# A change to a kernel

A Trainium2 kernel in Tile for eight cores. Each change is traced through the code before it is run; then its result is given, and at the end why.

## The reference

~~~python
import numpy as np
import jax
import jax.numpy as jnp
def _softmax(x, axis=-1):
    return jax.nn.softmax(x, axis=axis)
def _gelu(x):
    return jax.nn.gelu(x, approximate=True)
def _silu(x):
    return jax.nn.silu(x)
def _sigmoid(x):
    return jax.nn.sigmoid(x)
def _layernorm(x, axis=-1, eps=1e-05):
    m = jnp.mean(x, axis=axis, keepdims=True)
    v = jnp.var(x, axis=axis, keepdims=True)
    return (x - m) / jnp.sqrt(v + eps)
def _scatter_add(tgt, idx, src, axis=0):
    return tgt.at[idx].add(src)
def _segment_sum(src, seg, n):
    return jax.ops.segment_sum(src, seg, n)
kernel_name = 'mk_flamingo_gated_d1_seqx_r4_2f8323'
def setup_float32(seed: int=0):
    np.random.seed(seed)
    _w = jnp.asarray
    def _rec_inputs():
        import jax
        import jax.numpy as jnp
        _rk = jax.random.key(0)
        x = -7.109e-05 + 0.9999 * jax.random.normal(jax.random.fold_in(_rk, 1), (16, 128, 1024), jnp.float32)
        _lenS = 128 - jax.random.randint(jax.random.fold_in(_rk, 7), (16,), 0, max(1, 128 // 4) + 1, jnp.int32)
        _lenS2 = 128 - jax.random.randint(jax.random.fold_in(_rk, 8), (16,), 0, max(1, 128 // 4) + 1, jnp.int32)
        _ctx_4096P = jax.random.normal(jax.random.fold_in(_rk, 11), (16, 16, 1024), jnp.float32)
        _ctx_4096c = jax.random.dirichlet(jax.random.fold_in(_rk, 511), 0.3 * jnp.ones((16,), jnp.float32), (16, 128))
        _ctx_4096t = jnp.einsum('bsk,bkd->bsd', _ctx_4096c, _ctx_4096P)
        _ctx_4096t = _ctx_4096t * jax.lax.rsqrt(jnp.mean(jnp.square(_ctx_4096t)) + 1e-12) * 0.953939
        ctx_4096 = -2.6191e-05 + 0.999952 * (_ctx_4096t + 0.3 * jax.random.normal(jax.random.fold_in(_rk, 611), (16, 128, 1024), jnp.float32))
        _g = jax.random.normal(jax.random.fold_in(_rk, 9001), (2, 1), jnp.float32)
        _g = jnp.sign(_g) * jnp.maximum(jnp.abs(_g), 1.0) + (_g == 0) * 1.0
        g_xattn = _g[0]
        g_ffn = _g[1]
        return (x, ctx_4096, g_xattn, g_ffn)
    x, ctx_4096, g_xattn, g_ffn = _rec_inputs()
    def _L0_xattn_setup():
        import jax, jax.numpy as jnp
        import numpy as np
        TEXT_DIM = 1024
        FEATURE_DIM = 1024
        def _xavier_uniform(key, shape):
            fan_in, fan_out = (shape[1], shape[0])
            limit = float(np.sqrt(6.0 / (fan_in + fan_out)))
            return jax.random.uniform(key, shape, jnp.float32, -limit, limit)
        key = jax.random.key(0)
        k1, k2, k3, k4 = jax.random.split(key, 4)
        text = jax.random.normal(k1, (8, 512, TEXT_DIM), jnp.float32)
        features = jax.random.normal(k2, (8, 144, FEATURE_DIM), jnp.float32)
        Wq = _xavier_uniform(k3, (FEATURE_DIM, TEXT_DIM))
        bq = jnp.zeros((FEATURE_DIM,), jnp.float32)
        Wk = _xavier_uniform(k4, (FEATURE_DIM, FEATURE_DIM))
        bk = jnp.zeros((FEATURE_DIM,), jnp.float32)
        return {'text': text, 'features': features, 'Wq': Wq, 'bq': bq, 'Wk': Wk, 'bk': bk}
    _L0_xattn_all = _L0_xattn_setup()
    _L0_xattn_in = {k: v for k, v in _L0_xattn_all.items() if k in ('Wq', 'bq', 'Wk', 'bk')}
    del _L0_xattn_all
    def _L0_ffn_setup():
        import jax, jax.numpy as jnp
        import numpy as np
        IN_F = 1024
        OUT_F = 1024
        RANK = 8
        NUM_EXPERTS = 64
        TOP_K = 16
        ROUTER_DIM = 16
        ALPHA = 32
        SCALING = ALPHA / TOP_K
        BOTTLENECK = NUM_EXPERTS * RANK
        key = jax.random.key(0)
        ks = jax.random.split(key, 5)
        x = jax.random.normal(ks[0], (4, 1024, IN_F), dtype=jnp.float32)
        bound_a = float(np.sqrt(6.0 / IN_F))
        A_w = jax.random.uniform(ks[1], (BOTTLENECK, IN_F), jnp.float32, -bound_a, bound_a)
        B_w = jax.random.normal(ks[2], (OUT_F, BOTTLENECK), dtype=jnp.float32) * 0.02
        Wq_w = jax.random.normal(ks[3], (ROUTER_DIM, IN_F), dtype=jnp.float32) * 0.02
        keys = jax.random.normal(ks[4], (NUM_EXPERTS, ROUTER_DIM), dtype=jnp.float32) * 0.01
        return {'x': x, 'A_w': A_w, 'B_w': B_w, 'Wq_w': Wq_w, 'keys': keys}
    _L0_ffn_all = _L0_ffn_setup()
    _L0_ffn_in = {k: v for k, v in _L0_ffn_all.items() if k in ('A_w', 'B_w', 'Wq_w', 'keys')}
    del _L0_ffn_all
    return {'x': x, 'ctx_4096': ctx_4096, 'g_xattn': g_xattn, 'g_ffn': g_ffn, 'L0_xattn_Wq': _L0_xattn_in['Wq'], 'L0_xattn_bq': _L0_xattn_in['bq'], 'L0_xattn_Wk': _L0_xattn_in['Wk'], 'L0_xattn_bk': _L0_xattn_in['bk'], 'L0_ffn_A_w': _L0_ffn_in['A_w'], 'L0_ffn_B_w': _L0_ffn_in['B_w'], 'L0_ffn_Wq_w': _L0_ffn_in['Wq_w'], 'L0_ffn_keys': _L0_ffn_in['keys']}
def reference_float32(x, ctx_4096, g_xattn, g_ffn, L0_xattn_Wq, L0_xattn_bq, L0_xattn_Wk, L0_xattn_bk, L0_ffn_A_w, L0_ffn_B_w, L0_ffn_Wq_w, L0_ffn_keys):
    import jax
    import jax.numpy as jnp
    def _L0_xattn_ref(text, features, Wq, bq, Wk, bk):
        import jax, jax.numpy as jnp
        import numpy as np
        TEXT_DIM = 1024
        FEATURE_DIM = 1024
        def _xavier_uniform(key, shape):
            fan_in, fan_out = (shape[1], shape[0])
            limit = float(np.sqrt(6.0 / (fan_in + fan_out)))
            return jax.random.uniform(key, shape, jnp.float32, -limit, limit)
        Q = jnp.einsum('btx,dx->btd', text, Wq) + bq
        K = jnp.einsum('bpx,dx->bpd', features, Wk) + bk
        scale = 1.0 / jnp.sqrt(jnp.asarray(K.shape[-1], K.dtype))
        scores = jnp.einsum('btd,bpd->btp', Q, K) * scale
        attn = jax.nn.softmax(scores, axis=-1)
        attended = jnp.einsum('btp,bpd->btd', attn, features)
        return attended
    def _L0_ffn_ref(x, A_w, B_w, Wq_w, keys):
        import jax, jax.numpy as jnp
        import numpy as np
        IN_F = 1024
        OUT_F = 1024
        RANK = 8
        NUM_EXPERTS = 64
        TOP_K = 16
        ROUTER_DIM = 16
        ALPHA = 32
        SCALING = ALPHA / TOP_K
        BOTTLENECK = NUM_EXPERTS * RANK
        q = jnp.einsum('bsd,rd->bsr', x, Wq_w)
        scores = jnp.einsum('bsr,er->bse', q, keys)
        top_vals, top_idx = jax.lax.top_k(scores, TOP_K)
        top_w = jax.nn.softmax(top_vals, axis=-1)
        gate = jnp.sum(jax.nn.one_hot(top_idx, NUM_EXPERTS, dtype=top_w.dtype) * top_w[..., None], axis=-2)
        z = jnp.einsum('bsd,nd->bsn', x, A_w)
        z = z.reshape(*z.shape[:-1], NUM_EXPERTS, RANK)
        z_gated = (z * gate[..., None]).reshape(*z.shape[:-2], BOTTLENECK)
        out = jnp.einsum('bsn,on->bso', z_gated, B_w) * SCALING
        return out
    x = x + jnp.tanh(g_xattn[0]) * _L0_xattn_ref(_layernorm(x, axis=-1), ctx_4096, L0_xattn_Wq, L0_xattn_bq, L0_xattn_Wk, L0_xattn_bk)
    x = x + jnp.tanh(g_ffn[0]) * _L0_ffn_ref(_layernorm(x, axis=-1), L0_ffn_A_w, L0_ffn_B_w, L0_ffn_Wq_w, L0_ffn_keys)
    return x
_drawn_inputs = setup_float32
def setup_float32(seed=0):
    import zlib
    import numpy as np
    out = dict(_drawn_inputs(seed))
    spreads = {'L0_xattn_bq': (0.0, 0.52), 'L0_xattn_bk': (0.0, 0.8)}
    factors = {}
    for name, (base, spread) in spreads.items():
        noise = np.random.default_rng([zlib.crc32(name.encode()), seed]).standard_normal(out[name].shape)
        drawn = base * np.exp(spread * noise) if base else spread * noise
        out[name] = jnp.asarray(drawn.astype(out[name].dtype))
    for name, factor in factors.items():
        out[name] = (out[name] * factor).astype(out[name].dtype)
    return out
def setup_inputs():
    return {k: jnp.asarray(v).astype(jnp.bfloat16) for k, v in setup_float32(0).items()}
def reference(**inputs):
    out = reference_float32(**{k: v.astype(jnp.float32) for k, v in inputs.items()})
    return jax.tree.map(lambda v: v.astype(jnp.bfloat16), out)
~~~

## The kernel

This version passes the check below.

~~~python
import concourse.bass as bass
from concourse import mybir
from concourse.libnrt import (
    PhysicalAddress,
    get_dma_mask_from_physical,
    logical_to_physical_core_id,
)
from concourse.masks import make_identity
BF = mybir.dt.bfloat16
F32 = mybir.dt.float32
AF = mybir.ActivationFunctionType
OP = mybir.AluOpType
AX = mybir.AxisListType
EPS = 1e-5
NEG = -3.0e38
ALL8 = ("core_a", "core_b", "hbm")
def input_shard_spec():
    return {
        "x": (ALL8, None, None),
        "ctx_4096": (ALL8, None, None),
        "L0_xattn_Wq": (None, ("core_a", "core_b")),
        "L0_xattn_Wk": (None, "hbm"),
        "L0_ffn_A_w": (ALL8, None),
        "L0_ffn_B_w": (ALL8, None),
    }
def _to_rank0(arm):
    rank = arm.logical % 8
    me = int(arm) % 128
    dst = logical_to_physical_core_id(arm.logical - rank, arm.node_id_4, trn_type="TRN2")
    pa = PhysicalAddress.from_phys(dst)
    return rank, pa, get_dma_mask_from_physical(me, dst)
def kernel(tc, ins, outs):
    nc = tc.nc
    x, ctx = ins["x"], ins["ctx_4096"]
    Wq, Wk = ins["L0_xattn_Wq"], ins["L0_xattn_Wk"]
    bq = ins["L0_xattn_bq"]
    A, B = ins["L0_ffn_A_w"], ins["L0_ffn_B_w"]
    Wr, keys = ins["L0_ffn_Wq_w"], ins["L0_ffn_keys"]
    gx, gf = ins["g_xattn"], ins["g_ffn"]
    out = outs[0]
    GROUPS = [list(range(8))]
    RUNS = [((1, 3), (3, 6), (6, 8)), ((1, 3), (3, 6), (6, 8)), ((1, 3), (3, 6), (6, 8)), ((1, 3), (3, 6), (6, 8))]
    with (
        tc.sbuf_pool(name="main", bufs=1) as sb,
        tc.sbuf_pool(name="work", bufs=2) as wk,
        tc.psum_pool(name="ps", bufs=4) as ps,
        tc.psum_pool(name="acc", bufs=1) as pacc,
    ):
        m_cols = (128, 128, 256)
        mall = [sb.tile([128, 8, 2 * n + n // 128], BF, name=f"mall{j}") for j, n in enumerate(m_cols)]
        wall_a = sb.tile([128, 8, 512], BF, name="wall_a")
        wall_b = sb.tile([128, 8, 512], BF, name="wall_b")
        gat = [
            [sb.tile([128, hi - lo, 512], BF, name=f"gat{p}_{lo}") for lo, hi in RUNS[p]] for p in range(4)
        ]
        wq_sb = sb.tile([128, 8, 256], BF, name="wq_sb")
        wk_sb = [sb.tile([128, 8, 256], BF, name=f"wk_sb{c}") for c in range(2)]
        bq_sb = sb.tile([128, 8], BF, name="bq_sb")
        xs = [sb.tile([128, 1024], BF, name=f"xs{b}") for b in range(2)]
        cs = [sb.tile([128, 1024], BF, name=f"cs{b}") for b in range(2)]
        a_sb = sb.tile([64, 1024], BF, name="a_sb")
        b_sb = sb.tile([128, 512], BF, name="b_sb")
        wr_sb = sb.tile([16, 1024], BF, name="wr_sb")
        key_sb = sb.tile([64, 16], BF, name="key_sb")
        g_sb = sb.tile([128, 2], BF, name="g_sb")
        wq_v = Wq.rearrange("(p k) c -> p k c", k=8)
        wk_v = Wk.rearrange("(p k) c -> p k c", k=8)
        k_lo, k_hi = slice(0, 4), slice(4, 8)
        nc.sync.dma_start(wk_sb[0][:, k_lo, :], wk_v[:, k_lo, 0:256])
        nc.scalar.dma_start(wq_sb[:, k_lo, :], wq_v[:, k_lo, :])
        nc.sync.dma_start(wk_sb[0][:, k_hi, :], wk_v[:, k_hi, 0:256])
        nc.scalar.dma_start(wq_sb[:, k_hi, :], wq_v[:, k_hi, :])
        nc.scalar.dma_start(bq_sb[:], bq.rearrange("(p k) -> p k", k=8))
        nc.sync.dma_start(xs[0][:], x[0])
        nc.sync.dma_start(wk_sb[1][:, k_lo, :], wk_v[:, k_lo, 256:512])
        nc.sync.dma_start(wk_sb[1][:, k_hi, :], wk_v[:, k_hi, 256:512])
        nc.sync.dma_start(xs[1][:], x[1])
        nc.scalar.preload_act_table_set("natural_log_exp_and_others")
        nc.sync.dma_start(wr_sb[:], Wr[:, :])
        nc.sync.dma_start(key_sb[:], keys[:, :])
        nc.sync.dma_start(g_sb[:, 0:1], gx[:].partition_broadcast(128))
        nc.sync.dma_start(g_sb[:, 1:2], gf[:].partition_broadcast(128))
        warm = sb.tile([128, 512], BF, name="warm")
        nc.vector.memset(warm[:], 0.0)
        eps_t = sb.tile([128, 1], F32, name="eps_t")
        nc.vector.memset(eps_t[:], EPS)
        ident = sb.tile([128, 128], BF, name="ident")
        make_identity(nc, ident[:])
        x2p = [[pacc.tile([128, 512], F32, name=f"x2_{b}{h}") for h in range(2)] for b in range(2)]
        with tc.collective(
            replica_groups=GROUPS,
            shared_outs=[t[:] for t in (*mall, wall_a, wall_b, *(t for g in gat for t in g))],
            sems=17,
        ) as cc:
            s_m, s_wa, s_wb = cc.sems[0:3], cc.sems[3], cc.sems[4]
            s_g = [cc.sems[5 + 3 * p : 8 + 3 * p] for p in range(4)]
            def clear_banks():
                for i in range(7):
                    b, h = divmod(i % 4, 2)
                    nc.tensor.matmul(x2p[b][h][:], warm[:, 0:128], warm[:], start=True, stop=True)
            def keep_warm(n):
                pw = ps.tile([128, 512], F32, name="pw", tag="ps")
                for _ in range(n):
                    nc.tensor.matmul(pw[:], warm[:, 0:128], warm[:], start=True, stop=True)
            def m_acc(c, i):
                return x2p[0][0][:, i * 256 : (i + 1) * 256] if c == 0 else x2p[1][i][:, 0:256]
            def m_mm(c, k0, k1):
                for k in range(k0, k1):
                    for i in range(2):
                        nc.tensor.matmul(
                            m_acc(c, i), wq_sb[:, k, i * 128 : (i + 1) * 128], wk_sb[c][:, k, :],
                            start=False, stop=(k == 7), skip_group_check=True,
                        )
            def m_send(j):
                c, n = (0, 128) if j < 2 else (1, 256)
                c0 = 128 * j if j < 2 else 0
                mine = sb.tile([128, 2 * n + n // 128], BF, name=f"mine{j}")
                pu = ps.tile([128, 2], F32, name=f"pu{j}", tag="ps")
                for y in range(n // 128):
                    for k in range(8):
                        nc.tensor.matmul(
                            pu[:, y : y + 1], wk_sb[c][:, k, c0 + y * 128 : c0 + (y + 1) * 128], bq_sb[:, k : k + 1],
                            start=(k == 0), stop=(k == 7),
                        )
                if c == 0:
                    nc.scalar.copy(
                        mine[:, 0:256].rearrange("p (i n) -> p i n", i=2),
                        x2p[0][0][:].rearrange("p (i n) -> p i n", i=2)[:, :, c0 : c0 + 128],
                    )
                else:
                    for i in range(2):
                        nc.scalar.copy(mine[:, i * 256 : (i + 1) * 256], m_acc(c, i))
                nc.scalar.mul(mine[:, 2 * n : 2 * n + n // 128], pu[:, 0 : n // 128], 1.0 / 32)
                inc = cc.remote_dma_broadcast_einops(mall[j][:], mine[:], remote_sem=s_m[j], repeat="R p f -> S p R f")
                cc.wait_inc(s_m[j], inc, acquire=[mall[j][:]])
            xnT = sb.tile([128, 8, 2, 128], BF, name="xnT")
            rstd1 = [sb.tile([128, 1], F32, name=f"rstd1_{b}") for b in range(2)]
            h1 = [sb.tile([128, 1], F32, name=f"hl_{b}") for b in range(2)]
            st1 = [sb.tile([128, 2, 6], F32, name=f"st{b}") for b in range(2)]
            mv1 = [sb.tile([128, 2], F32, name=f"mv{b}") for b in range(2)]
            xn = [sb.tile([128, 1024], BF, name=f"xn{b}") for b in range(2)]
            def ln1_stats(b, h):
                nc.vector.bn_stats(st1[b][:, h, :], xs[b][:, h * 512 : (h + 1) * 512])
            def ln1_rstd(b):
                nc.vector.bn_aggr(mv1[b][:], st1[b][:].rearrange("p a b -> p (a b)"))
                ln = wk.tile([128, 1], F32, name="ln")
                nc.scalar.activation(ln[:], mv1[b][:, 1:2], AF.Ln, bias=eps_t[:])
                nc.scalar.activation(rstd1[b][:], ln[:], AF.Exp, scale=-0.5)
                nc.scalar.mul(h1[b][:], ln[:], 0.5)
            def ln1_xn(b):
                nc.vector.tensor_scalar(xn[b][:], xs[b][:], mv1[b][:, 0:1], rstd1[b][:], OP.subtract, OP.mult)
            def xn_trans(b):
                px = [ps.tile([128, 4, 128], BF, name=f"px{j}", tag="ps") for j in range(2)]
                for k in range(8):
                    nc.tensor.transpose(px[k // 4][:, k % 4, :], xn[b][:, k * 128 : (k + 1) * 128], ident[:])
                nc.vector.tensor_copy(xnT[:, 0:4, b, :], px[0][:])
                (nc.vector.tensor_copy if b else nc.scalar.copy)(xnT[:, 4:8, b, :], px[1][:])
            wm_a = sb.tile([128, 512], BF, name="wm_a")
            wm_b = sb.tile([128, 512], BF, name="wm_b")
            asum = sb.tile([64, 1], F32, name="asum")
            ac = sb.tile([64, 1024], BF, name="ac")
            def a_sum():
                nc.scalar.activation(ac[:], a_sb[:], AF.Identity, accum_out=asum[:])
            def a_center():
                nc.vector.tensor_scalar(asum[:], asum[:], 1.0 / 1024, None, OP.mult)
                nc.vector.tensor_scalar(ac[:], a_sb[:], asum[:], None, OP.subtract)
            def a_share():
                pa = ps.tile([128, 8, 64], BF, name="pa", tag="ps")
                for k in range(8):
                    nc.tensor.transpose(pa[:, k, :], ac[:, k * 128 : (k + 1) * 128], ident[:64, :64])
                nc.vector.tensor_copy(wm_a[:], pa[:].rearrange("p k n -> p (k n)"))
                inc = cc.remote_dma_broadcast_einops(wall_a[:], wm_a[:], remote_sem=s_wa, repeat="R p f -> S p R f")
                cc.wait_inc(s_wa, inc, acquire=[wall_a[:]])
            def b_share():
                pb = ps.tile([128, 4, 128], BF, name="pb", tag="ps")
                for k in range(4):
                    nc.tensor.transpose(pb[:, k, :], b_sb[:, k * 128 : (k + 1) * 128], ident[:])
                nc.scalar.mul(wm_b[:], pb[:].rearrange("p k n -> p (k n)"), tg[:, 1:2])
            def b_send():
                inc = cc.remote_dma_broadcast_einops(wall_b[:], wm_b[:], remote_sem=s_wb, repeat="R p f -> S p R f")
                cc.wait_inc(s_wb, inc, acquire=[wall_b[:]])
            gT = sb.tile([128, 8, 256], BF, name="gT")
            uf = [sb.tile([128, 2, n // 128], F32, name=f"uf{j}") for j, n in enumerate(m_cols)]
            flip = [0]
            def g_tile(h, yy, b, act=None, bank=None):
                j, y2 = (yy, 0) if yy < 2 else (2, yy - 2)
                fresh = bank is not None
                if fresh:
                    c0 = 256 + h * 128
                    pg = x2p[1][bank][:, c0 : c0 + 128]
                else:
                    pg = ps.tile([128, 128], F32, name="pg", tag="ps")[:]
                for k in range(8):
                    ab, i = divmod(k, 2)
                    c0 = i * m_cols[j] + y2 * 128
                    nc.tensor.matmul(
                        pg, mall[j][:, ab * 2 + h, c0 : c0 + 128], xnT[:, k, b, :],
                        start=(k == 0 and not fresh), stop=(k == 7), skip_group_check=fresh,
                    )
                dst = gT[:, h * 4 + yy, b * 128 : (b + 1) * 128]
                flip[0] ^= 1
                if act is not None:
                    flip[0] = act
                if flip[0]:
                    nc.scalar.activation(dst, pg, AF.Identity, bias=uf[j][:, h, y2 : y2 + 1], scale=1.0 / 32)
                else:
                    nc.vector.tensor_scalar(dst, pg, 1.0 / 32, uf[j][:, h, y2 : y2 + 1], OP.mult, OP.add)
            T = [dict(), dict()]
            cT = sb.tile([128, 8, 2, 128], BF, name="cT")
            def c_trans(b):
                T[b]["pc"] = pc = [ps.tile([128, 4, 128], BF, name=f"pc{j}", tag="ps") for j in range(2)]
                for k in range(8):
                    nc.tensor.transpose(pc[k // 4][:, k % 4, :], cs[b][:, k * 128 : (k + 1) * 128], ident[:])
            def c_evac(b):
                nc.vector.tensor_copy(cT[:, 0:4, b, :], T[b]["pc"][0][:])
                nc.scalar.copy(cT[:, 4:8, b, :], T[b]["pc"][1][:])
            tg = sb.tile([128, 2], F32, name="tg")
            tgr = [sb.tile([128, 1], F32, name=f"tgr{b}") for b in range(2)]
            def gates():
                neg1 = sb.tile([128, 2], F32, name="neg1")
                nc.gpsimd.memset(neg1[:], -1.0)
                nc.gpsimd.tensor_scalar(tg[:], g_sb[:], 40.0, None, OP.min)
                nc.scalar.activation(tg[:], tg[:], AF.Exp, scale=2.0)
                nc.gpsimd.tensor_scalar(tg[:], tg[:], 1.0, None, OP.add)
                nc.gpsimd.tensor_tensor(tg[:], tg[:], neg1[:], OP.pow)
                nc.gpsimd.tensor_scalar(tg[:], tg[:], -2.0, 1.0, OP.mult, OP.add)
                for b in range(2):
                    nc.gpsimd.tensor_scalar(tgr[b][:], tg[:, 0:1], rstd1[b][:], None, OP.mult)
                nc.gpsimd.tensor_scalar(tg[:, 1:2], tg[:, 1:2], 2.0, None, OP.mult)
            rsum = sb.tile([16, 1], F32, name="rsum")
            wrc = sb.tile([16, 1024], BF, name="wrc")
            keyT = sb.tile([16, 64], BF, name="keyT")
            wrT = sb.tile([128, 8, 64], BF, name="wrT")
            def router_sum():
                nc.scalar.activation(wrc[:], wr_sb[:], AF.Identity, accum_out=rsum[:])
            def router_weights():
                nc.gpsimd.tensor_scalar(rsum[:], rsum[:], 1.0 / 1024, None, OP.mult)
                nc.gpsimd.tensor_scalar(wrc[:], wr_sb[:], rsum[:], None, OP.subtract)
            def router_keys():
                pk = ps.tile([16, 64], BF, name="pk", tag="ps")
                nc.tensor.transpose(pk[:], key_sb[:], ident[:64, :64])
                nc.vector.tensor_copy(keyT[:], pk[:])
            def router_weights_mm():
                pr = ps.tile([128, 8, 64], F32, name="pr", tag="ps")
                for k in range(8):
                    nc.tensor.matmul(pr[:, k, :], wrc[:, k * 128 : (k + 1) * 128], keyT[:], start=True, stop=True)
                nc.scalar.copy(wrT[:], pr[:])
            def scores(b):
                d = T[b]
                d["pS"] = pS = ps.tile([128, 128], F32, name="pS", tag="ps")
                for n, k in enumerate((0, 4, 1, 5, 2, 6, 3, 7)):
                    nc.tensor.matmul(
                        pS[:], gT[:, k, b * 128 : (b + 1) * 128], cT[:, k, b, :], start=(n == 0), stop=(n == 7)
                    )
            def row_max(b):
                T[b]["nmx"] = nmx = wk.tile([128, 1], F32, name="nmx")
                nc.vector.reduce_max(nmx[:], T[b]["pS"][:], axis=AX.X, negate=True)
            def softmax(b):
                d = T[b]
                nmx = d["nmx"]
                P = wk.tile([128, 128], BF, name="P")
                rs = wk.tile([128, 1], F32, name="rs")
                nc.scalar.activation(P[:], d["pS"][:], AF.Exp, bias=nmx[:], accum_out=rs[:])
                ri = wk.tile([128, 1], F32, name="ri")
                nc.vector.reciprocal(ri[:], rs[:])
                d["Pn"] = Pn = [wk.tile([128, 128], BF, name=f"Pn{j}") for j in range(2)]
                for j in (1, 0):
                    nc.vector.tensor_scalar(Pn[j][:], P[:], ri[:], tg[:, 0:1] if j else tgr[b][:], OP.mult, OP.mult)
            def x_part(b, h, eng):
                copy = nc.scalar.copy if eng == "act" else nc.vector.tensor_copy
                copy(x2p[b][h][:], xs[b][:, h * 512 : (h + 1) * 512])
            def p_trans(b):
                d = T[b]
                d["PT"] = PT = [wk.tile([128, 128], BF, name=f"PT{j}") for j in range(2)]
                for j in (1, 0):
                    pT = ps.tile([128, 128], BF, name="pT", tag="ps")
                    nc.tensor.transpose(pT[:], d["Pn"][j][:], ident[:])
                    nc.vector.tensor_copy(PT[j][:], pT[:])
            def y_mm(b, h):
                d = T[b]
                if not h:
                    d["yT"] = wk.tile([128, 8, 128], BF, name="yT")
                yT, hs = d["yT"], slice(h * 4, h * 4 + 4)
                pt = ps.tile([128, 4, 128], F32, name="pt", tag="ps")
                for k in range(4):
                    c0 = (h * 4 + k) * 128
                    nc.tensor.matmul(pt[:, k, :], ident[:], xnT[:, h * 4 + k, b, :], start=True, stop=False)
                    nc.tensor.matmul(pt[:, k, :], cs[b][:, c0 : c0 + 128], d["PT"][0][:], start=False, stop=True)
                nc.scalar.copy(yT[:, hs, :], pt[:])
            def x2_mm(b):
                for h in range(2):
                    nc.tensor.matmul(
                        x2p[b][h][:], T[b]["PT"][1][:], cs[b][:, h * 512 : (h + 1) * 512],
                        start=False, stop=True, skip_group_check=True,
                    )
            def stats2(b):
                d = T[b]
                st2 = wk.tile([128, 2, 6], F32, name="st2")
                for h in range(2):
                    nc.vector.bn_stats(st2[:, h, :], x2p[b][h][:])
                mv2 = wk.tile([128, 2], F32, name="mv2")
                ln2 = wk.tile([128, 1], F32, name="ln2")
                d["f"] = f = wk.tile([128, 1], F32, name="f")
                nc.vector.bn_aggr(mv2[:], st2[:].rearrange("p a b -> p (a b)"))
                nc.scalar.activation(ln2[:], mv2[:, 1:2], AF.Ln, bias=eps_t[:])
                nc.scalar.activation(f[:], ln2[:], AF.Exp, scale=-0.5, bias=h1[b][:])
            def ctx_router():
                pC = ps.tile([128, 64], F32, name="pC", tag="ps")
                for k in range(8):
                    nc.tensor.matmul(pC[:], cT[:, k, 1, :], wrT[:, k, :], start=(k == 0), stop=(k == 7))
                T[1]["cr"] = cr = sb.tile([128, 64], BF, name="cr")
                nc.vector.tensor_copy(cr[:], pC[:])
            def x_router():
                T[1]["pR"] = pR = x2p[0][0][:, 0:64]
                for k in range(8):
                    nc.tensor.matmul(
                        pR, xnT[:, k, 1, :], wrT[:, k, :], start=(k == 0), stop=False, skip_group_check=True
                    )
            def p_router():
                nc.tensor.matmul(
                    T[1]["pR"], T[1]["PT"][0][:], T[1]["cr"][:], start=False, stop=True, skip_group_check=True
                )
            def router_mm(b):
                d = T[b]
                pR = ps.tile([128, 64], F32, name="pR", tag="ps")[:]
                d["pR"] = pR
                for k in range(8):
                    nc.tensor.matmul(pR, d["yT"][:, k, :], wrT[:, k, :], start=(k == 0), stop=(k == 7))
            def top16(b):
                d = T[b]
                pR, f = d["pR"], d["f"]
                m8 = wk.tile([128, 2, 8], F32, name="m8")
                r2 = wk.tile([128, 64], F32, name="r2")
                d["r3"] = r3 = wk.tile([128, 64], F32, name="r3")
                d["nb"] = nb = wk.tile([128, 1], F32, name="nb")
                nc.vector.max(m8[:, 0, :], pR)
                nc.vector.match_replace(r2[:], m8[:, 0, :], pR, NEG)
                nc.vector.max(m8[:, 1, :], r2[:])
                nc.vector.tensor_scalar(nb[:], m8[:, 0, 0:1], f[:], -1.0, OP.mult, OP.mult)
                nc.vector.match_replace(r3[:], m8[:, 1, :], r2[:], NEG)
            def zmm(b):
                d = T[b]
                d["pz"] = []
                for e0 in (0, 4):
                    pz = ps.tile([128, 32, 8], F32, name="pz", tag="ps")
                    d["pz"].append(pz)
                    for k in range(8):
                        nc.tensor.matmul(
                            pz[:].rearrange("p e r -> p (e r)"),
                            d["yT"][:, k, :], wall_a[:, e0 : e0 + 4, k * 64 : (k + 1) * 64],
                            start=(k == 0), stop=(k == 7),
                        )
            def gate_exp(b):
                d = T[b]
                d["e"] = e = wk.tile([128, 64], F32, name="e")
                nc.scalar.activation(e[:], d["pR"], AF.Exp, bias=d["nb"][:], scale=d["f"][:])
            def gate(b):
                d = T[b]
                ge = wk.tile([128, 64], F32, name="ge")
                gs = wk.tile([128, 1], F32, name="gs")
                nc.vector.scalar_tensor_tensor(ge[:], d["r3"][:], -1.0e38, d["e"][:], OP.is_lt, OP.mult, accum_out=gs[:])
                gi = wk.tile([128, 1], F32, name="gi")
                nc.vector.reciprocal(gi[:], gs[:])
                nc.vector.tensor_scalar(gi[:], gi[:], d["f"][:], None, OP.mult)
                d["zg"] = zg = [wk.tile([128, 32, 8], BF, name=f"zg{j}") for j in range(2)]
                for j in range(2):
                    es = slice(32 * j, 32 * j + 32)
                    nc.vector.scalar_tensor_tensor(
                        zg[j][:], d["pz"][j][:], gi[:],
                        ge[:, es].unsqueeze(2).to_broadcast([128, 32, 8]), OP.mult, OP.mult,
                    )
            def gate_trans(b):
                d = T[b]
                d["zT"] = zT = [wk.tile([128, 2, 128], BF, name=f"zT{j}") for j in range(2)]
                for j in range(2):
                    pq = ps.tile([128, 2, 128], BF, name="pq", tag="ps")
                    zf = d["zg"][j][:].rearrange("p e r -> p (e r)")
                    for k in range(2):
                        nc.tensor.transpose(pq[:, k, :], zf[:, k * 128 : (k + 1) * 128], ident[:])
                    if j:
                        nc.vector.tensor_copy(zT[j][:], pq[:])
                    else:
                        nc.scalar.copy(zT[j][:], pq[:])
            def out_mm(b, h, k0=0, k1=4):
                d = T[b]
                for k in range(k0, k1):
                    nc.tensor.matmul(
                        x2p[b][h][:], d["zT"][k // 2][:, k % 2, :],
                        wall_b[:, 4 * h : 4 * h + 4, k * 128 : (k + 1) * 128],
                        start=False, stop=(k == 3), skip_group_check=True,
                    )
            def send(b, h):
                d, p = T[b], 2 * b + h
                r = sb.tile([128, 512], BF, name=f"res{p}")
                d[f"res{h}"] = r
                if b and h:
                    nc.vector.tensor_copy(r[:], x2p[b][h][:])
                else:
                    nc.scalar.copy(r[:], x2p[b][h][:])
                for arm in tc.SwitchCoreId([mybir.EngineType.Pool]):
                    rank, pa_, mask = _to_rank0(arm)
                    if rank:
                        g = next(i for i, (lo, hi) in enumerate(RUNS[p]) if lo <= rank < hi)
                        cc.remote_dma(
                            gat[p][g][:, rank - RUNS[p][g][0], :], r[:], remote_sem=s_g[p][g],
                            pid=pa_.pnc, routing_id=pa_.rid, dma_engine_mask=mask,
                        )
                    else:
                        for (lo, hi), sem, t in zip(RUNS[p], s_g[p], gat[p]):
                            total = 0
                            for q in range(lo, hi):
                                src = logical_to_physical_core_id(arm.logical + q, arm.node_id_4, trn_type="TRN2")
                                total += bin(get_dma_mask_from_physical(src, int(arm) % 128)).count("1")
                            cc.wait_inc(sem, total, acquire=[t[:]])
            ov = out.rearrange("(r b) t d -> b t r d", b=2)
            def store(b, h, first=0, last=4):
                p, hs = 2 * b + h, slice(h * 512, (h + 1) * 512)
                for g in range(first, last):
                    if g == 0:
                        nc.sync.dma_start(out[b][:, hs], T[b][f"res{h}"][:])
                    else:
                        lo, hi = RUNS[p][g - 1]
                        nc.sync.dma_start(
                            ov[b, :, lo:hi, hs], gat[p][g - 1][:], cond=(pid == 0), bounds_check="skip_entire_dma"
                        )
            L0 = ((0, 0), (1, 0), (0, 1), (1, 1))
            L1 = ((0, 2), (1, 2), (0, 3), (1, 3))
            with tc.manual_schedule():
                clear_banks()
                m_mm(0, 0, 8)
                ln1_stats(0, 0)
                ln1_stats(0, 1)
                m_send(0)
                m_send(1)
                nc.gpsimd.memset(a_sb[0:1, 0:1], 0.0)
                nc.sync.dma_start(a_sb[:], A[:, :])
                pid = nc.sync.partition_id()
                ln1_rstd(0)
                m_mm(1, 0, 8)
                ln1_xn(0)
                m_send(2)
                for b in range(2):
                    nc.gpsimd.memset(cs[b][0:1, 0:1], 0.0)
                    nc.sync.dma_start(cs[b][:], ctx[b])
                nc.gpsimd.memset(b_sb[0:1, 0:1], 0.0)
                nc.sync.dma_start(b_sb[:], B[:, :])
                ln1_stats(1, 0)
                xn_trans(0)
                nc.vector.tensor_copy(uf[0][:], mall[0][:, 0:2, 256:257])
                ln1_stats(1, 1)
                ln1_rstd(1)
                g_tile(*L0[0], 0, 0)
                nc.vector.tensor_copy(uf[1][:], mall[1][:, 0:2, 256:257])
                ln1_xn(1)
                g_tile(*L0[1], 0, 1)
                a_sum()
                g_tile(*L0[2], 0, 0)
                xn_trans(1)
                a_center()
                gates()
                g_tile(*L0[3], 0, 1)
                g_tile(*L0[0], 1, 1, 0)
                router_sum()
                router_weights()
                a_share()
                router_keys()
                g_tile(*L0[1], 1, 0, 1)
                nc.vector.tensor_copy(uf[2][:], mall[2][:, 0:2, 512:514])
                x_part(0, 0, "dve")
                g_tile(*L1[0], 0, 0)
                g_tile(*L1[1], 0, 1)
                x_part(0, 1, "dve")
                c_trans(0)
                c_evac(0)
                g_tile(*L1[2], 0, 1)
                g_tile(*L1[3], 0, 0)
                b_share()
                b_send()
                scores(0)
                row_max(0)
                softmax(0)
                g_tile(*L0[2], 1, 0, 1)
                g_tile(*L0[3], 1, 1, 0)
                router_weights_mm()
                p_trans(0)
                nc.vector.memset(x2p[1][1][:, 384:512], 0.0)
                x2_mm(0)
                y_mm(0, 0)
                y_mm(0, 1)
                stats2(0)
                g_tile(*L1[0], 1, 0)
                c_trans(1)
                c_evac(1)
                router_mm(0)
                top16(0)
                zmm(0)
                gate_exp(0)
                x_part(1, 0, "act")
                gate(0)
                g_tile(*L1[1], 1, 1)
                g_tile(*L1[2], 1, 1)
                g_tile(*L1[3], 1, 1, 1)
                ctx_router()
                gate_trans(0)
                scores(1)
                x_part(1, 1, "act")
                row_max(1)
                softmax(1)
                out_mm(0, 0)
                send(0, 0)
                store(0, 0)
                out_mm(0, 1, 0, 2)
                p_trans(1)
                out_mm(0, 1, 2, 3)
                x2_mm(1)
                y_mm(1, 0)
                y_mm(1, 1)
                stats2(1)
                x_router()
                p_router()
                out_mm(0, 1, 3, 4)
                zmm(1)
                top16(1)
                gate_exp(1)
                send(0, 1)
                store(0, 1)
                gate(1)
                gate_trans(1)
                out_mm(1, 0)
                send(1, 0)
                out_mm(1, 1)
                send(1, 1)
                store(1, 0, 0, 2)
                store(1, 1, 0, 1)
                store(1, 0, 2)
                store(1, 1, 1)
~~~

## The check

Each version is built for the chip and then run in the instruction-level simulator with its race detector on. The run must end, and the outputs must be finite and agree with the reference within bounds. A version can fail by a data race, a semaphore race, a deadlock, NaN or inf, wrong values, a read of memory that it has not written, or a refusal by the build. The simulator fills memory that was never written with NaN and refuses most reads of bytes that still belong to an earlier tile. Tile gives a tile its slot at its first write; tiles of one tag take their slots in the order in which the code first writes them, while other ready work may be reordered; a deadlock over slots is found when the kernel is built.

## Change 1, to the kernel above

~~~diff
--- before.py
+++ after.py
@@ -39,7 +39,9 @@
     gx, gf = ins["g_xattn"], ins["g_ffn"]
     out = outs[0]
     GROUPS = [list(range(8))]
-    RUNS = [((1, 3), (3, 6), (6, 8)), ((1, 3), (3, 6), (6, 8)), ((1, 3), (3, 6), (6, 8)), ((1, 3), (3, 6), (6, 8))]
+    HEAD = ((1, 3, 1), (3, 6, 1), (6, 8, 1))
+    TAIL = ((1, 2, 1), (2, 5, 2), (3, 6, 2), (6, 8, 1))
+    RUNS = [[range(*g) for g in gs] for gs in (HEAD, HEAD, TAIL, TAIL)]
     with (
         tc.sbuf_pool(name="main", bufs=1) as sb,
         tc.sbuf_pool(name="work", bufs=2) as wk,
@@ -51,7 +53,7 @@
         wall_a = sb.tile([128, 8, 512], BF, name="wall_a")
         wall_b = sb.tile([128, 8, 512], BF, name="wall_b")
         gat = [
-            [sb.tile([128, hi - lo, 512], BF, name=f"gat{p}_{lo}") for lo, hi in RUNS[p]] for p in range(4)
+            [sb.tile([128, len(g), 512], BF, name=f"gat{p}_{g[0]}") for g in RUNS[p]] for p in range(4)
         ]
         wq_sb = sb.tile([128, 8, 256], BF, name="wq_sb")
         wk_sb = [sb.tile([128, 8, 256], BF, name=f"wk_sb{c}") for c in range(2)]
@@ -90,10 +92,10 @@
         with tc.collective(
             replica_groups=GROUPS,
             shared_outs=[t[:] for t in (*mall, wall_a, wall_b, *(t for g in gat for t in g))],
-            sems=17,
+            sems=19,
         ) as cc:
             s_m, s_wa, s_wb = cc.sems[0:3], cc.sems[3], cc.sems[4]
-            s_g = [cc.sems[5 + 3 * p : 8 + 3 * p] for p in range(4)]
+            s_g = [cc.sems[5:8], cc.sems[8:11], cc.sems[11:15], cc.sems[15:19]]
             def clear_banks():
                 for i in range(7):
                     b, h = divmod(i % 4, 2)
@@ -340,14 +342,12 @@
                 nc.vector.match_replace(r3[:], m8[:, 1, :], r2[:], NEG)
             def zmm(b):
                 d = T[b]
-                d["pz"] = []
-                for e0 in (0, 4):
-                    pz = ps.tile([128, 32, 8], F32, name="pz", tag="ps")
-                    d["pz"].append(pz)
-                    for k in range(8):
+                d["pz"] = [ps.tile([128, 32, 8], F32, name=f"pz{j}", tag="ps") for j in range(2)]
+                for j, ks in ((0, range(4)), (1, range(4)), (0, range(4, 8)), (1, range(4, 8))):
+                    for k in ks:
                         nc.tensor.matmul(
-                            pz[:].rearrange("p e r -> p (e r)"),
-                            d["yT"][:, k, :], wall_a[:, e0 : e0 + 4, k * 64 : (k + 1) * 64],
+                            d["pz"][j][:].rearrange("p e r -> p (e r)"),
+                            d["yT"][:, k, :], wall_a[:, 4 * j : 4 * j + 4, k * 64 : (k + 1) * 64],
                             start=(k == 0), stop=(k == 7),
                         )
             def gate_exp(b):
@@ -400,28 +400,28 @@
                 for arm in tc.SwitchCoreId([mybir.EngineType.Pool]):
                     rank, pa_, mask = _to_rank0(arm)
                     if rank:
-                        g = next(i for i, (lo, hi) in enumerate(RUNS[p]) if lo <= rank < hi)
+                        g = next(i for i, run in enumerate(RUNS[p]) if rank in run)
                         cc.remote_dma(
-                            gat[p][g][:, rank - RUNS[p][g][0], :], r[:], remote_sem=s_g[p][g],
+                            gat[p][g][:, RUNS[p][g].index(rank), :], r[:], remote_sem=s_g[p][g],
                             pid=pa_.pnc, routing_id=pa_.rid, dma_engine_mask=mask,
                         )
                     else:
-                        for (lo, hi), sem, t in zip(RUNS[p], s_g[p], gat[p]):
+                        for run, sem, t in zip(RUNS[p], s_g[p], gat[p]):
                             total = 0
-                            for q in range(lo, hi):
+                            for q in run:
                                 src = logical_to_physical_core_id(arm.logical + q, arm.node_id_4, trn_type="TRN2")
                                 total += bin(get_dma_mask_from_physical(src, int(arm) % 128)).count("1")
                             cc.wait_inc(sem, total, acquire=[t[:]])
             ov = out.rearrange("(r b) t d -> b t r d", b=2)
-            def store(b, h, first=0, last=4):
+            def store(b, h, first=0, last=5):
                 p, hs = 2 * b + h, slice(h * 512, (h + 1) * 512)
-                for g in range(first, last):
+                for g in range(first, min(last, 1 + len(RUNS[p]))):
                     if g == 0:
                         nc.sync.dma_start(out[b][:, hs], T[b][f"res{h}"][:])
                     else:
-                        lo, hi = RUNS[p][g - 1]
+                        run = RUNS[p][g - 1]
                         nc.sync.dma_start(
-                            ov[b, :, lo:hi, hs], gat[p][g - 1][:], cond=(pid == 0), bounds_check="skip_entire_dma"
+                            ov[b, :, run[0] : run[-1] + 1 : run.step, hs], gat[p][g - 1][:], cond=(pid == 0), bounds_check="skip_entire_dma"
                         )
             L0 = ((0, 0), (1, 0), (0, 1), (1, 1))
             L1 = ((0, 2), (1, 2), (0, 3), (1, 3))
@@ -455,16 +455,16 @@
                 g_tile(*L0[1], 0, 1)
                 a_sum()
                 g_tile(*L0[2], 0, 0)
+                g_tile(*L0[3], 0, 1)
                 xn_trans(1)
                 a_center()
                 gates()
-                g_tile(*L0[3], 0, 1)
+                router_keys()
                 g_tile(*L0[0], 1, 1, 0)
                 router_sum()
                 router_weights()
+                g_tile(*L0[1], 1, 0, 1)
                 a_share()
-                router_keys()
-                g_tile(*L0[1], 1, 0, 1)
                 nc.vector.tensor_copy(uf[2][:], mall[2][:, 0:2, 512:514])
                 x_part(0, 0, "dve")
                 g_tile(*L1[0], 0, 0)
@@ -478,11 +478,11 @@
                 b_send()
                 scores(0)
                 row_max(0)
+                g_tile(*L0[2], 1, 0, 1)
                 softmax(0)
-                g_tile(*L0[2], 1, 0, 1)
                 g_tile(*L0[3], 1, 1, 0)
+                p_trans(0)
                 router_weights_mm()
-                p_trans(0)
                 nc.vector.memset(x2p[1][1][:, 384:512], 0.0)
                 x2_mm(0)
                 y_mm(0, 0)
@@ -513,24 +513,22 @@
                 p_trans(1)
                 out_mm(0, 1, 2, 3)
                 x2_mm(1)
+                out_mm(0, 1, 3, 4)
+                send(0, 1)
+                store(0, 1)
                 y_mm(1, 0)
+                stats2(1)
                 y_mm(1, 1)
-                stats2(1)
                 x_router()
                 p_router()
-                out_mm(0, 1, 3, 4)
                 zmm(1)
                 top16(1)
                 gate_exp(1)
-                send(0, 1)
-                store(0, 1)
                 gate(1)
                 gate_trans(1)
                 out_mm(1, 0)
                 send(1, 0)
                 out_mm(1, 1)
                 send(1, 1)
-                store(1, 0, 0, 2)
-                store(1, 1, 0, 1)
-                store(1, 0, 2)
+                store(1, 0)
                 store(1, 1, 1)
~~~

### Trace

1. The hunks, in diff order:
   - `RUNS` becomes lists of `range` objects. HEAD is (1,2), (3,4,5), (6,7). TAIL is (1), (2,4), (3,5), (6,7) for p=2 and p=3.
   - `gat` takes its shapes from `len(g)` and its names from `g[0]`.
   - `sems` goes from 17 to 19, and `s_g` is re-sliced.
   - `zmm` creates two `pz` tiles of tag `ps` and interleaves their k halves.
   - `send` picks the group by `rank in run` and the slot by `.index(rank)`.
   - `store` clamps `last` to `1 + len(RUNS[p])` and slices rows with a step.
   - Early schedule: `g_tile(*L0[3], 0, 1)` moves above `xn_trans(1)`, `router_keys()` moves up, and `a_share()` moves below `g_tile(*L0[1], 1, 0, 1)`.
   - Middle schedule: `g_tile(*L0[2], 1, 0, 1)` goes before `softmax(0)`, and `p_trans(0)` before `router_weights_mm()`.
   - Tail schedule: the last quarter of `out_mm(0, 1)`, `send(0, 1)` and `store(0, 1)` move up. `stats2(1)` goes between the two `y_mm`. Four final store calls become two.

2. Groups and tiles. Do the TAIL ranges cover ranks 1 to 7 once each? `range(1,2,1)` gives 1, `range(2,5,2)` gives 2,4, `range(3,6,2)` gives 3,5, and `range(6,8,1)` gives 6,7, so each rank appears once. The tile names for p=3 are gat3_1, gat3_2, gat3_3 and gat3_6, all distinct. The slots sum to 1+2+2+2 = 7 per p, as before (2+3+2), so SBUF does not grow. Coverage closes, with the note that rank 0 is in no group.

3. Semaphores. The indices are 0–2 for m, 3 and 4 for the walls, then 5:8, 8:11, 11:15 and 15:19. The last index is 18, so 19 semaphores suffice and no slices overlap. For p=3, rank 4 picks g=1 with index 1, writes `gat[3][1][:, 1, :]` and raises `s_g[3][1]`. Rank 0 sums the masks for q=2 and q=4 and waits on that same semaphore with `acquire=[t[:]]`. Rank 7 picks g=3, index 1. Each semaphore serves one tile and one wait, whose total is the sum over that group's senders, so a different increment cannot satisfy it. This closes.

4. `zmm` interleave. Could the start of `pz1` clear the bits of `pz0`? Each is [128,256] F32, 1 KiB, and Tile pads a PSUM tile to one bank, so two live tiles never share a bank. The Trainium skill's PSUM page limits the clear by `first_mm` to the bank that holds the output. In each bank k runs 0..7 in order, start at k=0 and stop at k=7. The wall slices are 0:4 and 4:8, as with `e0`. First writes come in the order pz0, pz1. In `zmm(0)` the live tiles are pR, pz0 and pz1, three of four slots; earlier `pc` tiles are released by `c_evac(0)`/`c_evac(1)`, issued before. In `zmm(1)` pR is `x2p[0][0][:, 0:64]`, so pz0 and pz1 take two slots. `gate_trans(1)` gets the other two, after the `pt` copies. No engine waits here on a later instruction of its own.

5. Early reorder. `g_tile(*L0[3], 0, 1)` is h=1, yy=1, b=0 or, more exactly, arguments (h=1, yy=1, b=0, act=1). It reads `xnT[:, k, 0, :]`, written by `xn_trans(0)`, and `uf[1]`, written above it. `router_keys` reads `key_sb` (DMA near the top) and `ident`. `g_tile(*L0[0], 1, 1, 0)` is b=1, after `xn_trans(1)`. `g_tile(*L0[1], 1, 0, 1)` uses `x2p[1][1][:, 384:512]`, still zero from `clear_banks`, and `uf[0]`. `a_share` reads `ac` from `a_center`. `keyT` precedes `router_weights_mm`. All sources still come first.

6. The `flip` counter needs care, because its value follows call order. The order of the `g_tile` calls among themselves is unchanged: L0 0..3 for b=0, then L0[0], L0[1] for b=1, and so on. So the evacuating engines are the same. This closes.

7. Middle reorder. `g_tile(*L0[2], 1, 0, 1)` writes `x2p[1][1][:, 256:384]` and is evacuated by DVE. It takes no `ps` slot, so pS waits only for `row_max` and the Exp. `L0[3]` then uses `x2p[1][0][:, 384:512]`, another untouched column block. The memset of `x2p[1][1][:, 384:512]` still follows L0[1]'s evacuation and precedes `L1[3]` on bank 1. `p_trans(0)` needs `Pn` from `softmax(0)`, issued above. `pr` is copied to `wrT` before `router_mm(0)` reads it. This closes.

8. Tail reorder. `out_mm(0, 1, 3, 4)` reads `zT[1]` and `wall_b` and completes `x2p[0][1]`; k pieces 0:2, 2:3 and 3:4 all precede `send(0, 1)`. `x_router` has `start=(k == 0)` on `x2p[0][0]`, which clears only that bank's bits. `send(0, 0)` read that bank earlier, and `x2p[0][1]` is another tile and bank. `stats2(1)` reads `x2p[1][0]` and `x2p[1][1]` after `x2_mm(1)` and before `out_mm(1, 0)`. It does not need `yT`. `f` is ready before `top16(1)`. On rank 0 the Pool wait for p=1 depends on other cores' `send(0, 1)`, which do not wait on rank 0's tail. No cycle appears.

9. Stepped store. For run (2,4) the slice is `2 : 5 : 2`, rows 2 and 4, two entries against `gat` of len 2. For (3,5) it is `3 : 6 : 2`. For (1) it is `1 : 2 : 1`. The inner `d` dimension stays contiguous and the step is on the DRAM side, in r. Shapes agree. For p=0 and p=1 the clamp gives min(5, 4), so g = 0..3. For p=2 it gives min(5, 5), so g = 0..4.

10. Final stores: is every (b, h, g) still issued once? Before, `store(1, 0, 0, 2)` did g=0,1 for p=2, `store(1, 1, 0, 1)` did g=0 for p=3, `store(1, 0, 2)` did g=2,3, and `store(1, 1, 1)` did g=1..3. After, `store(1, 0)` does p=2, g=0..4. `store(1, 1, 1)` has first=1, so g=1..4. No call remains that reaches g=0 for p=3.

11. What does that drop? The g=0 branch is `nc.sync.dma_start(out[b][:, hs], T[b][f"res{h}"][:])`, here `out[1][:, 512:1024]` from `res3`. Could a gathered store write the same bytes on rank 0? In `ov`, `out[1]` is r=0, b=1. The groups of p=3 start at r=1 (step 2), and p=2 writes columns 0:512. `store(0, 1)` writes b=0 only. So nothing writes `out[1][:, 512:1024]`. `send(1, 1)` still fills `res3`, but on rank 0 no instruction reads it.

12. The final output therefore holds a [128, 512] block for batch 1 that was never written. The simulator fills such memory with NaN. No instruction of the kernel reads that block, so no read refusal comes first; the finiteness test of the outputs meets it.

13. Weighing: the build, semaphores, slots and bank accumulation show no fault. The missing own-half store is certain on every schedule and makes the output non-finite. The forecast is NaN in the output, with a wrong-values report only if the output buffer started finite.

Verdict before the run: it produces NaN or inf (chance of passing: 3 in 100).

### Result

The version gave wrong values.

~~~text
AssertionError: relative error 1.778179e-01 > 2e-2
assert 0.17781785056249463 < 0.02
~~~

## Trying a fix

Steps 10 and 11 found it: `store(1, 1, 1)` skips g=0, so `out[1][:, 512:1024]` stays unwritten. That is one of 32 equal blocks; zeros there give about sqrt(1/32) = 0.177, near 0.1778 against 0.02. The output buffer likely started finite, hence no NaN.

~~~diff
--- before.py
+++ after.py
@@ -532,3 +532,3 @@
                 send(1, 1)
                 store(1, 0)
-                store(1, 1, 1)
+                store(1, 1)
~~~

With first=0 the call issues g=0 to g=4 for p=3, so `res3` reaches its half of `out[1]` and every group is still stored once. The new DMA writes bytes no other store touches and follows `send(1, 1)`, which fills `res3`. No tile, slot or semaphore of the collective is added. The size of the error matches one missing block, which leaves little room for a second fault in the values. Chance of passing: 95 in 100.

The patched version passed the check.

The pass confirms that the missing g=0 store for p=3 was the only fault the check met; the patched version was not run on a chip. The patch cures it and keeps the merge into two calls. `res3` is now stored behind the gathered p=2 stores on the sync queue. A `store(1, 1, 0, 1)` placed after `send(1, 1)`, before `store(1, 0)`, would be another place to mend.

## Why change 1 failed

The code decides: each output block needs a store. Before the change, `store(1, 1, 0, 1)` supplied the core's own half for p=3, so the later `store(1, 1, 1)` could start at the gathered groups. The two calls were halves of one split. The change merged the p=2 pair but removed only the first half of the p=3 pair.

A chip would be harmed too, because the failing program contains no instruction that writes the block.

The trace in hindsight. Steps 10 and 11 reached the cause. Step 12 went wrong: "The simulator fills such memory with NaN." It assumed that this holds for the kernel's output tensor in DRAM as well, and step 13 ranked NaN first on that basis while naming the finite start only as a side case. No printed line gives the initial content of the output, so NaN against wrong values was not settled by the kernel. A count of the blocks could have sized the wrong-values case beforehand and shown it to be far above the bound.

Step 8 also errs in speaking of "the Pool wait for p=1". `cc.wait_inc(sem, total, acquire=[t[:]])` executes nothing by default and holds no engine; later accesses of the group's tile, here the gathered stores, wait for the count. Its conclusion that there is no cycle stands, as both the failing version and the patched version ran to the end. Step 6 gives a wrong reason for its right conclusion: every `g_tile` call passes `act`, which overwrites `flip[0]`, so the evacuating engine does not depend on the order of the calls.

To carry over. When a change merges or renumbers partial store calls, list every (b, h, g) block before and after and check that each is issued exactly once. Do not assume that an unwritten output tensor reads as NaN; it may show up as wrong values.
